# A change to a kernel

A Trainium2 kernel in Tile for eight cores. Each change is traced through the code before it is run; then its result is given, and at the end why.

## The inputs

From the reference program:

~~~python
kernel_name = 'mk_adaln_d1_jaxref_r8_b2a806'
~~~

The reference program's inputs, by name, type and shape, before any split over the cores:

~~~text
L0_attn_hidden_states: bfloat16 [2, 512, 512]
L0_attn_Wq: bfloat16 [512, 4096]
L0_attn_bq: bfloat16 [4096]
L0_attn_Wk: bfloat16 [512, 1024]
L0_attn_bk: bfloat16 [1024]
L0_attn_Wv: bfloat16 [512, 1024]
L0_attn_bv: bfloat16 [1024]
L0_attn_Wo: bfloat16 [4096, 512]
L0_attn_bo: bfloat16 [512]
L0_ffn_gate_w: bfloat16 [8, 512]
L0_ffn_base_w: bfloat16 [512, 512]
L0_ffn_base_b: bfloat16 [512]
L0_ffn_lora_A: bfloat16 [8, 16, 512]
L0_ffn_lora_B: bfloat16 [8, 512, 16]
L0_c: bfloat16 [2, 512]
L0_wmod: bfloat16 [512, 3072]
~~~

## The kernel

This version passes the check below.

~~~python
import contextlib
import numpy as np
import ml_dtypes
import concourse.bass as bass
import concourse.tile as tile
from concourse import mybir
from concourse.libnrt import (
    PhysicalAddress,
    get_dma_mask_from_physical,
    logical_to_physical_core_id,
)
BF = mybir.dt.bfloat16
F32 = mybir.dt.float32
ACTF = mybir.ActivationFunctionType
ALU = mybir.AluOpType
AX = mybir.AxisListType
ENG = mybir.EngineType
EPS = 1e-5
NH = 8
QS = 128.0 ** -0.5
BIG = 3.0e38
def input_shard_spec():
    hd = ("core_b", "hbm")
    return {
        "L0_attn_hidden_states": ("core_a", None, None),
        "L0_c": ("core_a", None),
        "L0_attn_Wq": (None, hd),
        "L0_attn_bq": (hd,),
        "L0_attn_Wk": (None, hd),
        "L0_attn_bk": (hd,),
        "L0_attn_Wv": (None, hd),
        "L0_attn_bv": (hd,),
        "L0_attn_Wo": (hd, None),
    }
def _tables():
    half = 64
    inv = 1.0 / 10000.0 ** (np.arange(half, dtype=np.float32) / half)
    ang = np.arange(512, dtype=np.float32)[None, :] * inv[:, None].astype(np.float32)
    c, s = np.cos(ang), np.sin(ang)
    bf = ml_dtypes.bfloat16
    ident = np.eye(128, dtype=np.float32)
    mask = np.where(np.arange(128)[None, :] <= np.arange(128)[:, None], 0.0, 1e30)
    cs = np.concatenate([np.concatenate([c, c]), np.concatenate([s, -s])], axis=1)
    mk = np.concatenate([np.zeros((128, 384)), mask], axis=1)
    return ident.astype(bf), cs.astype(bf), mk.astype(bf)
def kernel(tc, ins, outs):
    nc = tc.nc
    x, out = ins["L0_attn_hidden_states"], outs[0]
    ident_np, cs_np, mask_np = _tables()
    ident_d = nc.inline_tensor(ident_np, name="ident_d")
    cs_d = nc.inline_tensor(cs_np, name="cs_d")
    mask_d = nc.inline_tensor(mask_np, name="mask_d")
    with contextlib.ExitStack() as st:
        cst = st.enter_context(tc.sbuf_pool(name="cst", bufs=1))
        wk = st.enter_context(tc.sbuf_pool(name="wk", bufs=3))
        pw = st.enter_context(tc.sbuf_pool(name="pw", bufs=4))
        sm = st.enter_context(tc.sbuf_pool(name="sm", bufs=4))
        pss = st.enter_context(tc.psum_pool(name="pss", bufs=3))
        pst = st.enter_context(tc.psum_pool(name="pst", bufs=2))
        psa = st.enter_context(tc.psum_pool(name="psa", bufs=1))
        cpb = psa.tile([128, 512], F32, name="cpb")
        acc = [psa.tile([128, 2, 256], F32, name=f"acc{n}") for n in range(2)]
        def tp_half():
            return pst.tile([128, 512], BF, name="tp")
        pid = nc.sync.partition_id()
        xt = cst.tile([128, 4, 512], BF, name="xt")
        xi = x[0].rearrange("(i p) d -> p i d", p=128)
        c_rows = cst.tile([4, 128], BF, name="c_rows")
        ident = cst.tile([128, 128], BF, name="ident")
        wm1 = cst.tile([128, 4, 1024], BF, name="wm1")
        cs = cst.tile([128, 1024], BF, name="cs")
        maskt = cst.tile([128, 512], BF, name="maskt")
        wkt = cst.tile([128, 4, 256], BF, name="wkt")
        wqt = cst.tile([128, 4, 1024], BF, name="wqt")
        wvt = cst.tile([128, 4, 256], BF, name="wvt")
        b_rows = cst.tile([20, 128], BF, name="b_rows")
        wmod_v = ins["L0_wmod"].rearrange("(k p) n -> p k n", p=128)
        wq_v = ins["L0_attn_Wq"].rearrange("(k p) n -> p k n", p=128)
        nc.sync.dma_start(out=xt[:, 0, :], in_=xi[:, 0])
        nc.scalar.dma_start(out=c_rows[:], in_=ins["L0_c"][0].rearrange("(k p) -> k p", p=128))
        nc.scalar.dma_start(out=ident[:], in_=ident_d[:, :])
        nc.sync.dma_start(out=xt[:, 1, :], in_=xi[:, 1])
        nc.sync.dma_start(out=xt[:, 2:4, :], in_=xi[:, 2:4])
        nc.scalar.dma_start(out=wm1[:, :, 0:512], in_=wmod_v[:, :, 0:512])
        nc.sync.dma_start(out=wm1[:, :, 512:1024], in_=wmod_v[:, :, 512:1024])
        nc.sync.dma_start(out=wkt[:], in_=ins["L0_attn_Wk"].rearrange("(k p) n -> p k n", p=128))
        nc.sync.dma_start(out=wqt[:, :, 0:256], in_=wq_v[:, :, 0:256])
        nc.sync.dma_start(out=cs[:], in_=cs_d[:, :])
        nc.sync.dma_start(out=wvt[:], in_=ins["L0_attn_Wv"].rearrange("(k p) n -> p k n", p=128))
        for name, lo, n in (("L0_attn_bq", 0, 8), ("L0_attn_bk", 8, 2), ("L0_attn_bv", 10, 2),
                            ("L0_attn_bo", 12, 4), ("L0_ffn_base_b", 16, 4)):
            nc.gpsimd.dma_start(out=b_rows[lo:lo + n, :], in_=ins[name].rearrange("(k p) -> k p", p=128))
        nc.gpsimd.dma_start(out=maskt[:], in_=mask_d[:, :])
        nc.sync.dma_start(out=wqt[:, :, 256:1024], in_=wq_v[:, :, 256:1024])
        wot = cst.tile([128, 8, 512], BF, name="wot")
        nc.sync.dma_start(out=wot[:], in_=ins["L0_attn_Wo"].rearrange("(h p) n -> p h n", p=128))
        wm2 = cst.tile([128, 4, 2048], BF, name="wm2")
        nc.sync.dma_start(out=wm2[:], in_=wmod_v[:, :, 1024:3072])
        bw = cst.tile([128, 4, 512], BF, name="bw")
        nc.sync.dma_start(out=bw[:], in_=ins["L0_ffn_base_w"].rearrange("(o p) d -> p o d", p=128))
        la = cst.tile([128, 512], BF, name="la")
        nc.sync.dma_start(out=la[:], in_=ins["L0_ffn_lora_A"].rearrange("e r d -> (e r) d"))
        gw = cst.tile([8, 512], BF, name="gw")
        nc.sync.dma_start(out=gw[:], in_=ins["L0_ffn_gate_w"][:, :])
        lb = cst.tile([128, 4, 8, 16], BF, name="lb")
        for o in range(4):
            nc.sync.dma_start(out=lb[:, o], in_=ins["L0_ffn_lora_B"].rearrange("e (o p) r -> p o e r", p=128)[:, o])
        xo = cst.tile([128, 512], BF, name="xo")
        for g in range(2):
            nc.sync.dma_start(out=xo[g * 64:(g + 1) * 64, :],
                              in_=x[0, bass.ds((pid % 4) * 64 + (256 if g == 0 else 0), 64), :])
        C, S = cs[:, 0:512], cs[:, 512:1024]
        epst = cst.tile([128, 1], F32, name="epst")
        nc.vector.memset(epst[:], EPS)
        oneb = cst.tile([128, 128], BF, name="oneb")
        nc.vector.memset(oneb[:], 1.0 / 512.0)
        nc.scalar.preload_act_table_set("natural_log_exp_and_others")
        tx = [cst.tile([128, 4, 4, 64], BF, name=f"tx{g}") for g in range(2)]
        rx = [cst.tile([128, 4, 4, 64], BF, name=f"rx{g}") for g in range(2)]
        ysend = [cst.tile([64, 512], BF, name=f"ysend{g}") for g in range(2)]
        yall = [cst.tile([64, 8, 512], BF, name=f"yall{g}") for g in range(2)]
        ms = tc.manual_schedule()
        ms.__enter__()
        mv = cst.tile([128, 4, 2], F32, name="mv")
        rs = cst.tile([128, 4], F32, name="rs")
        silT = cst.tile([128, 4], BF, name="silT")
        xn = cst.tile([128, 4, 512], BF, name="xn")
        hT = cst.tile([128, 4, 512], BF, name="hT")
        def stats(i):
            stt = sm.tile([128, 6], F32, name="stt")
            nc.vector.bn_stats(stt[:], xt[:, i, :])
            nc.vector.bn_aggr(mv[:, i, :], stt[:])
        def rstd(i):
            nc.scalar.activation(rs[:, i:i + 2], mv[:, i:i + 2, 1], ACTF.Ln, bias=epst[:])
            nc.scalar.activation(rs[:, i:i + 2], rs[:, i:i + 2], ACTF.Exp, scale=-0.5)
        def norm(i):
            nc.vector.tensor_scalar(xn[:, i, :], xt[:, i, :], mv[:, i, 0:1], rs[:, i:i + 1],
                                    ALU.subtract, ALU.mult)
        def warm(n):
            for _ in range(n):
                nc.tensor.matmul(cpb[:, 0:128], lhsT=oneb[:], rhs=oneb[:], start=True, stop=True)
        hps = [pss.tile([128, 2, 512], BF, name="ps") for _ in range(2)]
        def xtrans(i):
            for k in range(4):
                nc.tensor.transpose(hps[k // 2][:, k % 2, i * 128:(i + 1) * 128],
                                    xn[:, i, k * 128:(k + 1) * 128], ident[:])
        warm(30)
        cT = tp_half()
        nc.tensor.transpose(cT[:, 0:4], c_rows[:], ident[0:4, 0:4])
        warm(16)
        e_c = sm.tile([128, 4], F32, name="e_c")
        nmr = cst.tile([128, 1], F32, name="nmr")
        nc.scalar.activation(e_c[:], cT[:, 0:4], ACTF.Exp, scale=-1.0)
        stats(0)
        stats(1)
        rstd(0)
        stats(2)
        stats(3)
        rstd(2)
        nc.vector.tensor_scalar_add(e_c[:], e_c[:], 1.0)
        nc.vector.reciprocal(e_c[:], e_c[:])
        nc.vector.tensor_tensor(silT[:], cT[:, 0:4], e_c[:], ALU.mult)
        norm(0)
        nc.vector.scalar_tensor_tensor(nmr[:], mv[:, 2, 0:1], -1.0, rs[:, 2:3], ALU.mult, ALU.mult)
        nc.scalar.activation(xn[:, 2, :], xt[:, 2, :], ACTF.Identity, bias=nmr[:], scale=rs[:, 2:3])
        norm(1)
        norm(3)
        warm(12)
        xtrans(0)
        xtrans(1)
        mod_ps = pss.tile([128, 8], F32, name="ps")
        for j in range(8):
            for k in range(4):
                nc.tensor.matmul(mod_ps[:, j:j + 1], lhsT=wm1[:, k, j * 128:(j + 1) * 128],
                                 rhs=silT[:, k:k + 1], start=(k == 0), stop=(k == 3))
        xtrans(3)
        xtrans(2)
        sa = cst.tile([128, 4], F32, name="sa")
        ca1 = cst.tile([128, 4], F32, name="ca1")
        nc.vector.tensor_copy(sa[:], mod_ps[:, 0:4])
        nc.vector.tensor_scalar_add(ca1[:], mod_ps[:, 4:8], 1.0)
        for k in range(4):
            tp = hps[k // 2][:, k % 2, :]
            if k < 2:
                nc.vector.tensor_scalar(hT[:, k, :], tp, ca1[:, k:k + 1], sa[:, k:k + 1], ALU.mult, ALU.add)
            else:
                nc.scalar.activation(hT[:, k, :], tp, ACTF.Identity, bias=sa[:, k:k + 1], scale=ca1[:, k:k + 1])
        bp = tp_half()
        nc.tensor.transpose(bp[:, 0:20], b_rows[:], ident[0:20, 0:20])
        bT = cst.tile([128, 20], F32, name="bT")
        nc.vector.tensor_copy(bT[:], bp[:, 0:20])
        bqs = cst.tile([128, 8], F32, name="bqs")
        nc.vector.tensor_scalar_mul(bqs[:], bT[:, 0:8], -QS)
        ms.__exit__(None, None, None)
        region = []
        def manual(*engines):
            if region:
                region.pop().__exit__(None, None, None)
            if engines:
                region.append(tc.manual_schedule(engines=set(engines)))
                region[0].__enter__()
        manual(ENG.PE, ENG.Pool)
        kr = cst.tile([128, 2, 512], BF, name="kr")
        qr = cst.tile([128, NH, 512], BF, name="qr")
        vt = cst.tile([128, 4, 2, 128], BF, name="vt")
        def rope(dst, ps, bias, scale, fast):
            qb = wk.tile([128, 512], BF, name="qb")
            t1 = wk.tile([128, 512], BF, name="t1")
            t2 = wk.tile([128, 512], BF, name="t2")
            e = nc.vector if fast else nc.gpsimd
            def first():
                nc.scalar.activation(qb[:], ps, ACTF.Identity, bias=bias, scale=scale)
                e.tensor_tensor(t1[:], qb[:], C, ALU.mult)
            def second():
                nc.vector.tensor_tensor(t2[0:64, :], qb[64:128, :], S[64:128, :], ALU.mult)
                nc.vector.tensor_tensor(t2[64:128, :], qb[0:64, :], S[0:64, :], ALU.mult)
                e.tensor_tensor(dst, t1[:], t2[:], ALU.add)
            return [first, second]
        def proj(wt, col):
            ps = pss.tile([128, 512], F32, name="ps")
            for k in (0, 2, 1, 3):
                nc.tensor.matmul(ps[:], lhsT=wt[:, k, col:col + 128], rhs=hT[:, k, :],
                                 start=(k == 0), stop=(k == 3))
            return ps
        def proj_k(g, fast=False):
            ps = proj(wkt, g * 128)
            return rope(kr[:, g, :], ps[:], bT[:, 8 + g:9 + g], 1.0, fast)
        def proj_q(h, fast=False):
            ps = proj(wqt, h * 128)
            return rope(qr[:, h, :], ps[:], bqs[:, h:h + 1], -QS, fast)
        def proj_v(i2):
            ps = pss.tile([128, 512], F32, name="ps")
            for i in (2 * i2, 2 * i2 + 1):
                for k in range(4):
                    nc.tensor.matmul(ps[:, (i % 2) * 256:(i % 2 + 1) * 256],
                                     lhsT=hT[:, k, i * 128:(i + 1) * 128], rhs=wvt[:, k, :],
                                     start=(k == 0), stop=(k == 3))
            nc.scalar.copy(vt[:, 2 * i2:2 * i2 + 2, :, :], ps[:].rearrange("p (i g n) -> p i g n", i=2, g=2))
        mdx = cst.tile([128, 16], F32, name="mdx")
        gb2 = cst.tile([128, 4], F32, name="gb2")
        gabo = cst.tile([128, 4], F32, name="gabo")
        gbb = cst.tile([128, 4], F32, name="gbb")
        bwT = cst.tile([128, 4, 512], BF, name="bwT")
        lgT = cst.tile([128, 4, 136], BF, name="lgT")
        lbT = cst.tile([128, 512], BF, name="lbT")
        xr = cst.tile([128, 4, 128], F32, name="xr")
        gbv = cst.tile([128, 4], F32, name="gbv")
        cbs = cst.tile([128, 4, 33], BF, name="cbs")
        nc.gpsimd.memset(cbs[:], 0.0)
        one1 = cst.tile([33, 128], BF, name="one1")
        nc.gpsimd.memset(one1[:], 1.0)
        rowb = cst.tile([33, 512], BF, name="rowb")
        rowg = cst.tile([33, 136], BF, name="rowg")
        ga2 = cst.tile([64, 136], F32, name="ga2")
        mp = cpb[:, 272:288]
        def mod2_mm(part):
            for j in range(part * 4, part * 4 + 4):
                for k in range(4):
                    nc.tensor.matmul(mp[:, j:j + 1], lhsT=wm2[:, k, j * 128:(j + 1) * 128],
                                     rhs=silT[:, k:k + 1], start=(k == 0), stop=(k == 3))
        def mod2():
            sg = sm.tile([128, 16], F32, name="sg")
            ab = sm.tile([128, 16], F32, name="ab")
            nc.vector.tensor_scalar(sg[:], mp, 0.0, 0.5, ALU.is_ge, ALU.subtract)
            nc.vector.tensor_scalar_mul(ab[:], mp, -1.0)
            nc.vector.tensor_tensor(ab[:], ab[:], mp, ALU.max)
            nc.vector.tensor_scalar(ab[:], ab[:], 0.25, 2.0, ALU.max, ALU.mult)
            nc.vector.tensor_tensor(mdx[:], ab[:], sg[:], ALU.mult)
            nc.vector.tensor_copy(mdx[:, 4:8], mp[:, 4:8])
            nc.vector.tensor_scalar_add(mdx[:, 8:12], mp[:, 8:12], 1.0)
            nc.vector.tensor_scalar_mul(gb2[:], mdx[:, 12:16], 2.0)
            nc.vector.tensor_copy(cbs[:, :, 0], mdx[:, 8:12])
            nc.vector.tensor_copy(cbs[:, :, 32], mdx[:, 4:8])
            nc.vector.tensor_tensor(gabo[:], mdx[:, 0:4], bT[:, 12:16], ALU.mult)
            nc.vector.tensor_tensor(gbb[:], mdx[:, 12:16], bT[:, 16:20], ALU.mult)
        def gb_fold(o):
            lbo = lb[:, o].rearrange("p e r -> p (e r)")
            if o < 2:
                nc.vector.tensor_scalar_mul(bw[:, o, :], bw[:, o, :], mdx[:, 12 + o:13 + o])
                nc.vector.tensor_scalar_mul(lbo, lbo, gb2[:, o:o + 1])
            else:
                nc.gpsimd.tensor_tensor(bw[:, o, :], bw[:, o, :], mdx[:, 12 + o:13 + o].broadcast_to([128, 512]),
                                        ALU.mult)
                nc.gpsimd.tensor_tensor(lbo, lbo, gb2[:, o:o + 1].broadcast_to([128, 128]), ALU.mult)
        later = []
        def const_tp():
            return pst.tile([128, 512], BF, name="tp")
        def const_bw(k):
            tp = const_tp()
            for o in range(4):
                nc.tensor.transpose(tp[:, o * 128:(o + 1) * 128], bw[:, o, k * 128:(k + 1) * 128], ident[:])
            later.append(lambda: nc.vector.tensor_copy(bwT[:, k, :], tp[:]))
        def const_lora():
            tp = pst.tile([128, 544], BF, name="tp")
            for k in range(4):
                nc.tensor.transpose(tp[:, k * 128:(k + 1) * 128], la[:, k * 128:(k + 1) * 128], ident[:])
                nc.tensor.transpose(tp[:, 512 + k * 8:520 + k * 8], gw[:, k * 128:(k + 1) * 128], ident[0:8, 0:8])
            def rest():
                nc.scalar.copy(lgT[:, :, 0:128], tp[:, 0:512].rearrange("p (k e) -> p k e", k=4))
                nc.scalar.copy(lgT[:, :, 128:136], tp[:, 512:544].rearrange("p (k e) -> p k e", k=4))
            later.append(rest)
        def const_lb():
            tp = const_tp()
            for o in range(4):
                nc.tensor.transpose(tp[:, o * 128:(o + 1) * 128], lb[:, o].rearrange("p e r -> p (e r)"), ident[:])
            later.append(lambda: nc.vector.tensor_copy(lbT[:], tp[:]))
        def const_rowg():
            tp = pst.tile([128, 136], F32, name="tp")
            for k in range(4):
                nc.tensor.matmul(tp[0:33, :], lhsT=cbs[:, k, :], rhs=lgT[:, k, :], start=(k == 0), stop=(k == 3))
            later.append(lambda: nc.vector.tensor_copy(rowg[:], tp[0:33, :]))
        def const_rowb():
            tp = pst.tile([128, 512], F32, name="tp")
            for k in range(4):
                nc.tensor.matmul(tp[0:33, :], lhsT=cbs[:, k, :], rhs=bwT[:, k, :], start=(k == 0), stop=(k == 3))
            later.append(lambda: nc.scalar.copy(rowb[:], tp[0:33, :]))
        def const_rep():
            tp = pst.tile([128, 144], F32, name="tp")
            nc.tensor.matmul(tp[0:64, 0:136], lhsT=one1[32:33, 0:64], rhs=rowg[32:33, :], start=True, stop=True)
            for o in range(4):
                nc.tensor.matmul(tp[:, 136 + o:137 + o], lhsT=rowb[32:33, o * 128:(o + 1) * 128],
                                 rhs=one1[32:33, 0:1], start=True, stop=True)
            def rest():
                nc.vector.tensor_copy(ga2[:], tp[0:64, 0:136])
                nc.vector.tensor_tensor(gbv[:], tp[:, 136:140], gbb[:], ALU.add)
            later.append(rest)
        def const_x():
            tp = const_tp()
            for k in range(4):
                nc.tensor.transpose(tp[:, k * 128:(k + 1) * 128], xo[:, k * 128:(k + 1) * 128], ident[:])
            def rest():
                for k in range(4):
                    nc.scalar.activation(xr[:, k, :], tp[:, k * 128:(k + 1) * 128], ACTF.Identity,
                                         bias=gabo[:, k:k + 1])
            later.append(rest)
        class Unit:
            def __init__(self, h, tiles, grp):
                self.h, self.tiles, self.grp = h, tiles, grp
            def scores(self):
                h, g = self.h, self.h // 4
                n = len(self.tiles)
                self.off = [0] * n
                for a in range(1, n):
                    self.off[a] = self.off[a - 1] + (self.tiles[a - 1] + 1) * 128
                self.tot = self.off[-1] + (self.tiles[-1] + 1) * 128
                self.nm = sm.tile([128, 2], F32, name="nm")
                self.sl = sm.tile([128, 2], F32, name="sl")
                self.pr = pw.tile([128, 512], BF, name="pr")
                self.sp = pss.tile([128, 512], F32, name="ps")
                for a, i in enumerate(self.tiles):
                    L = (i + 1) * 128
                    nc.tensor.matmul(self.sp[:, self.off[a]:self.off[a] + L],
                                     lhsT=qr[:, h, i * 128:(i + 1) * 128], rhs=kr[:, g, 0:L],
                                     start=True, stop=True)
            def softmax(self):
                for a, i in enumerate(self.tiles):
                    L = (i + 1) * 128
                    s = self.sp[:, self.off[a]:self.off[a] + L]
                    nc.vector.tensor_tensor_reduce(s, s, maskt[:, 512 - L:512], 1.0, BIG, ALU.add, ALU.min,
                                                   self.nm[:, a:a + 1])
                for a, i in enumerate(self.tiles):
                    L = (i + 1) * 128
                    o = self.off[a]
                    nc.scalar.activation(self.pr[:, o:o + L], self.sp[:, o:o + L], ACTF.Exp, scale=-1.0,
                                         bias=self.nm[:, a:a + 1], accum_out=self.sl[:, a:a + 1])
            def norm(self):
                n = len(self.tiles)
                nc.vector.reciprocal(self.sl[:, 0:n], self.sl[:, 0:n])
                for a, i in enumerate(self.tiles):
                    p = self.pr[:, self.off[a]:self.off[a] + (i + 1) * 128]
                    nc.vector.tensor_scalar_mul(p, p, self.sl[:, a:a + 1])
            def transp_mm(self):
                self.tp = pst.tile([128, 512], BF, name="tp")
                self.pt = pw.tile([128, 512], BF, name="pt")
                at = [0, 1, 2, 3] if len(self.tiles) == 1 else [1, 2, 0]
                for j in range(self.tot // 128):
                    nc.tensor.transpose(self.tp[:, at[j] * 128:(at[j] + 1) * 128],
                                        self.pr[:, j * 128:(j + 1) * 128], ident[:])
            def transp_evac(self):
                nc.vector.tensor_copy(self.pt[:, 0:self.tot], self.tp[:, 0:self.tot])
            def pv(self):
                h, g = self.h, self.h // 4
                self.cp = cpb[:, 0:256]
                if len(self.tiles) == 1:
                    i = self.tiles[0]
                    for j in range(i + 1):
                        nc.tensor.matmul(self.cp[:, (i % 2) * 128:(i % 2 + 1) * 128], lhsT=vt[:, j, g, :],
                                         rhs=self.pt[:, j * 128:(j + 1) * 128], start=(j == 0), stop=(j == i))
                else:
                    nc.tensor.matmul(self.cp, lhsT=vt[:, 0, g, :], rhs=self.pt[:, 0:256], start=True, stop=False)
                    nc.tensor.matmul(self.cp[:, 128:256], lhsT=vt[:, 1, g, :], rhs=self.pt[:, 256:384],
                                     start=False, stop=True)
        ctx = {}
        def ctx_evac(u):
            g = u.h // 4
            c = wk.tile([128, 256], BF, name="ctx")
            nc.scalar.activation(c[:], u.cp, ACTF.Identity, bias=bT[:, 10 + g:11 + g])
            ctx[u.h] = c
        def wo(h):
            for n in range(4):
                nc.tensor.matmul(acc[n // 2][:, n % 2, :], lhsT=wot[:, h, n * 128:(n + 1) * 128], rhs=ctx[h][:],
                                 start=(h == 0 and n % 2 == 0), stop=(h == NH - 1 and n % 2 == 1))
        def acc_evac(g):
            for n in range(4):
                src = acc[n // 2][:, n % 2, :].rearrange("p (j t) -> p j t", j=4)
                if n < 2:
                    nc.scalar.activation(tx[g][:, :, n, :], src, ACTF.Copy, scale=mdx[:, n:n + 1])
                else:
                    nc.vector.tensor_scalar_mul(tx[g][:, :, n, :], src, mdx[:, n:n + 1])
        with tc.collective(replica_groups=[list(range(8))], sems=5,
                           shared_outs=[r[:] for r in rx] + [y[:] for y in yall]) as cc:
            def arms():
                for arm in tc.SwitchCoreId([ENG.Pool]):
                    chip = arm.logical - arm.logical % 8
                    yield arm, arm.logical % 8, [
                        logical_to_physical_core_id(chip + r, arm.node_id_4) for r in range(8)]
            def dst_of(arm, phys, ap, sem):
                pa = PhysicalAddress.from_phys(phys, node_id=arm.node_id_4)
                return bass.Dst(ap, rid=pa.rid, pnc=pa.pnc, write_sem=sem.sem)
            def exchange(g):
                for arm, me, phys in arms():
                    b, s = me // 4, me % 4
                    cc.remote_dma_fused([
                        bass.RemoteDMATransfer(
                            dma_engine_mask=0xF << (4 * (s ^ j)), src=tx[g][:, j],
                            dst=dst_of(arm, phys[4 * b + j], rx[g][:, s], cc.sems[g]))
                        for j in range(4)])
                cc.wait_inc(cc.sems[g], 16, acquire=[rx[g][:]])
            def y_sem(g, me):
                return cc.sems[2 + g + (me >= 4 and g)]
            def send_y(g):
                for arm, me, phys in arms():
                    if me:
                        cc.remote_dma_fused([bass.RemoteDMATransfer(
                            dma_engine_mask=get_dma_mask_from_physical(phys[me], phys[0]), src=ysend[g][:],
                            dst=dst_of(arm, phys[0], yall[g][:, me], y_sem(g, me)))])
            def wait_y(g, ranks=range(1, 8)):
                for arm, me, phys in arms():
                    if not me:
                        cc.wait_inc(y_sem(g, ranks[0]), sum(
                            get_dma_mask_from_physical(phys[r], phys[0]).bit_count() for r in ranks),
                            acquire=[yall[g][:, ranks[0]:ranks[-1] + 1]])
            def chain(g):
                tok = slice(g * 64, (g + 1) * 64)
                xp = pst.tile([128, 4, 64], F32, name="tp")
                for s in range(4):
                    nc.tensor.matmul(xp[:].rearrange("p k t -> p (k t)"), lhsT=ident[:],
                                     rhs=rx[g][:, s].rearrange("p k t -> p (k t)"), start=(s == 0), stop=(s == 3))
                x1 = sm.tile([128, 4, 64], BF, name="x1")
                nc.vector.tensor_tensor(x1[:], xp[:], xr[:, :, tok], ALU.add)
                sq = sm.tile([128, 4, 64], BF, name="sq")
                nc.vector.tensor_tensor(sq[:], x1[:], x1[:], ALU.mult)
                def bck(ap):
                    return ap.rearrange("p (k o) -> p k o", o=1).broadcast_to([128, 4, 64])
                x1s = sm.tile([128, 4, 64], BF, name="x1s")
                nc.vector.tensor_tensor(x1s[:], x1[:], bck(mdx[:, 8:12]), ALU.mult)
                x1c = sm.tile([128, 4, 64], BF, name="x1c")
                nc.gpsimd.tensor_tensor(x1c[:], x1[:], bck(gbv[:]), ALU.add)
                yield
                stp = pst.tile([128, 128], F32, name="tp")
                for k in range(4):
                    nc.tensor.matmul(stp[0:64, 0:1], lhsT=x1[:, k, :], rhs=oneb[:, 0:1], start=(k == 0), stop=(k == 3))
                for k in range(4):
                    nc.tensor.matmul(stp[0:1, 64:128], lhsT=oneb[:, 0:1], rhs=x1[:, k, :],
                                     start=(k == 0), stop=(k == 3))
                for k in range(4):
                    nc.tensor.matmul(stp[0:64, 1:2], lhsT=sq[:, k, :], rhs=oneb[:, 0:1], start=(k == 0), stop=(k == 3))
                rp = pss.tile([64, 512], F32, name="ps")
                for k in range(4):
                    nc.tensor.matmul(rp[:, k * 128:(k + 1) * 128], lhsT=x1c[:, k, :], rhs=ident[:],
                                     start=(k == 0), stop=(k == 3))
                nm = sm.tile([64, 1], F32, name="nm_")
                nc.vector.tensor_scalar_mul(nm[:], stp[0:64, 0:1], -1.0)
                epm = sm.tile([64, 1], F32, name="epm")
                nc.vector.tensor_scalar(epm[:], stp[0:64, 0:1], nm[:], EPS, ALU.mult, ALU.add)
                rstd = sm.tile([64, 1], F32, name="rstd")
                nc.scalar.activation(rstd[:], stp[0:64, 1:2], ACTF.Ln, bias=epm[:])
                nc.scalar.activation(rstd[:], rstd[:], ACTF.Exp, scale=-0.5)
                nmr_ = sm.tile([1, 64], BF, name="nmr_")
                nc.vector.tensor_scalar_mul(nmr_[:], stp[0:1, 64:128], -1.0)
                rr = sm.tile([64, 512], F32, name="rr")
                nc.scalar.copy(rr[:], rp[:])
                yield
                gp = pss.tile([128, 136], F32, name="ps")
                for k in range(4):
                    nc.tensor.matmul(gp[0:64, :], lhsT=x1s[:, k, :], rhs=lgT[:, k, :], start=(k == 0), stop=False)
                nc.tensor.matmul(gp[0:64, :], lhsT=nmr_[:], rhs=rowg[0:1, :], start=False, stop=True)
                yb = pss.tile([64, 512], F32, name="ps")
                for k in range(4):
                    nc.tensor.matmul(yb[:], lhsT=x1s[:, k, :], rhs=bwT[:, k, :], start=(k == 0), stop=False)
                nc.tensor.matmul(yb[:], lhsT=nmr_[:], rhs=rowb[0:1, :], start=False, stop=True)
                lg = sm.tile([64, 8], F32, name="lg")
                nc.vector.scalar_tensor_tensor(lg[:], gp[0:64, 128:136], rstd[:], ga2[:, 128:136], ALU.mult, ALU.add)
                low = sm.tile([64, 128], F32, name="low")
                nc.vector.scalar_tensor_tensor(low[:], gp[0:64, 0:128], rstd[:], ga2[:, 0:128], ALU.mult, ALU.add)
                m8 = sm.tile([64, 8], F32, name="m8")
                nc.vector.max(m8[:], lg[:])
                nm1 = sm.tile([64, 1], F32, name="nm1")
                nc.vector.tensor_scalar_mul(nm1[:], m8[:, 0:1], -1.0)
                ex = sm.tile([64, 8], F32, name="ex")
                nc.scalar.activation(ex[:], lg[:], ACTF.Exp, bias=nm1[:])
                def bcr(ap):
                    return ap.rearrange("p (e o) -> p e o", o=1).broadcast_to([64, 8, 16])
                ml = sm.tile([64, 8, 16], F32, name="ml")
                nc.vector.scalar_tensor_tensor(ml[:], bcr(lg[:]), m8[:, 1:2], low[:].rearrange("p (e r) -> p e r", e=8),
                                               ALU.is_ge, ALU.mult)
                lw = sm.tile([64, 8, 16], BF, name="lw")
                nc.vector.tensor_tensor(lw[:], ml[:], bcr(ex[:]), ALU.mult)
                yield
                tp = tp_half()
                nc.tensor.transpose(tp[:, 0:64], lw[:].rearrange("p e r -> p (e r)"), ident[0:64, 0:64])
                lwT = sm.tile([128, 64], BF, name="lwT")
                nc.scalar.copy(lwT[:], tp[:, 0:64])
                wg = sm.tile([64, 8], F32, name="wg")
                ws = sm.tile([64, 1], F32, name="ws")
                nc.vector.scalar_tensor_tensor(wg[:], lg[:], m8[:, 1:2], ex[:], ALU.is_ge, ALU.mult, accum_out=ws[:])
                rb = sm.tile([64, 512], F32, name="rb")
                nc.vector.scalar_tensor_tensor(rb[:], yb[:], rstd[:], rr[:], ALU.mult, ALU.add)
                nc.vector.reciprocal(ws[:], ws[:])
                yield
                yl = pss.tile([64, 512], F32, name="ps")
                nc.tensor.matmul(yl[:], lhsT=lwT[:], rhs=lbT[:], start=True, stop=True)
                nc.vector.scalar_tensor_tensor(ysend[g][:], yl[:], ws[:], rb[:], ALU.mult, ALU.add)
                send_y(g)
            adds = []
            def flush():
                for f in list(adds):
                    f.pop(0)()
                    if not f:
                        adds.remove(f)
            adds.append(proj_k(0, True))
            flush()
            adds.append(proj_q(0, True))
            flush()
            adds.append(proj_k(1))
            flush()
            proj_v(0)
            adds.append(proj_q(1, True))
            flush()
            proj_v(1)
            adds.append(proj_q(2))
            flush()
            manual(ENG.PE, ENG.Pool, ENG.DVE, ENG.Activation)
            ua = [Unit(h, [i], 0) for h in range(NH) for i in (3, 2)]
            ub = [Unit(h, [1, 0], 1) for h in range(NH)]
            units = ua + ub
            NU = len(units)
            units[0].scores()
            chA = None
            def consts(t):
                for o in {8: (0, 2), 9: (1, 3)}.get(t, ()):
                    gb_fold(o)
                if t == 10:
                    const_lora()
                if 11 <= t < 15:
                    const_bw(t - 11)
                if t == 15:
                    const_lb()
                if t == 16:
                    const_x()
                if t == 17:
                    const_rowg()
                if t == 18:
                    const_rowb()
                if t == 20:
                    const_rep()
            def last_of_head(t):
                return 0 <= t < NU and units[t].tiles[0] != 3
            def loop(t):
                if last_of_head(t - 4):
                    ctx_evac(units[t - 4])
                if t + 1 < NU:
                    units[t + 1].scores()
                if 0 <= t - 2 < NU:
                    units[t - 2].transp_mm()
                if 0 <= t - 3 < NU:
                    units[t - 3].pv()
                consts(t)
                if t < NU:
                    units[t].softmax()
                if 0 <= t - 1 < NU:
                    units[t - 1].norm()
                if 0 <= t - 2 < NU:
                    units[t - 2].transp_evac()
                flush()
                while later:
                    later.pop(0)()
                for u in {20: (), 21: units[16:18]}.get(t, units[max(t - 4, 0):max(t - 3, 0)]):
                    if u.tiles[0] != 3:
                        wo(u.h)
                        if u.h == NH - 1:
                            acc_evac(u.grp)
                            exchange(u.grp)
                if t % 2 == 0 and t // 2 + 3 < NH:
                    adds.append(proj_q(t // 2 + 3))
                if 3 <= t < 7:
                    mod2_mm(t - 3)
                if t == 6:
                    later.append(mod2)
            for t in range(NU):
                loop(t)
            manual(ENG.PE, ENG.Pool)
            ch = [chain(0), chain(1)]
            loop(NU)
            next(ch[0])
            loop(NU + 1)
            next(ch[0])
            loop(NU + 2)
            next(ch[0])
            loop(NU + 3)
            next(ch[0])
            warm(4)
            next(ch[0], None)
            manual(ENG.PE, ENG.Pool, ENG.DVE, ENG.Activation)
            warm(4)
            next(ch[1])
            warm(4)
            next(ch[1])
            wait_y(0)
            for _ in ch[1]:
                pass
            wait_y(1, range(1, 4))
            wait_y(1, range(4, 8))
        manual()
        ov = out.rearrange("b (g s p) d -> g p b s d", g=2, p=64)
        for arm in tc.SwitchCoreId([ENG.SP, ENG.Activation]):
            if arm.logical % 8 == 0:
                for g in range(2):
                    o = ov[1 - g]
                    nc.sync.dma_start(out=o[:, 0, 0], in_=ysend[g][:])
                    (nc.scalar if g else nc.sync).dma_start(out=o[:, 0, 1:4], in_=yall[g][:, 1:4])
                    nc.sync.dma_start(out=o[:, 1], in_=yall[g][:, 4:8])
~~~

## The check

Each version is built for the chip and then run in the instruction-level simulator with its race detector on. The run must end, and the outputs must be finite and agree with the reference within bounds. A version can fail by a data race, a semaphore race, a deadlock, NaN or inf, wrong values, a read of memory that it has not written, or a refusal by the build. The simulator fills memory that was never written with NaN and refuses most reads of bytes that still belong to an earlier tile. Tile gives a tile its slot at its first write; tiles of one tag take their slots in the order in which the code first writes them, while other ready work may be reordered; a deadlock over slots is found when the kernel is built. The race detector takes semaphore waits and drains, with what follows from them, as order. Queue order serves between TensorE's matmuls and transposes, except in the row-tile case below; on another engine it does not order a compute instruction's write after an earlier compute instruction's read, whatever the distance. It also counts as data races, when nothing orders them, two engines on one PSUM bank and 32-partition quadrant, reads included; two matmuls from different row tiles of one tiling mode into one bank and quadrant; and two Pool instructions in which different Q7 cores both read or both write the same 16 partitions, the cores being counted from each operand's start partition. A wait on an engine's compute instruction covers its earlier compute instructions. Most reads of SBUF or PSUM bytes last written under another tensor's name are refused, padding included.

## Change 1, to the kernel above

~~~diff
--- before.py
+++ after.py
@@ -289,7 +289,7 @@
             tp = const_tp()
             for o in range(4):
                 nc.tensor.transpose(tp[:, o * 128:(o + 1) * 128], bw[:, o, k * 128:(k + 1) * 128], ident[:])
-            later.append(lambda: nc.vector.tensor_copy(bwT[:, k, :], tp[:]))
+            later.append(lambda: (nc.scalar.copy if k % 2 else nc.vector.tensor_copy)(bwT[:, k, :], tp[:]))
         def const_lora():
             tp = pst.tile([128, 544], BF, name="tp")
             for k in range(4):
@@ -329,9 +329,10 @@
             for k in range(4):
                 nc.tensor.transpose(tp[:, k * 128:(k + 1) * 128], xo[:, k * 128:(k + 1) * 128], ident[:])
             def rest():
-                for k in range(4):
-                    nc.scalar.activation(xr[:, k, :], tp[:, k * 128:(k + 1) * 128], ACTF.Identity,
-                                         bias=gabo[:, k:k + 1])
+                xo_t = wk.tile([128, 4, 128], BF, name="qb")
+                nc.scalar.copy(xo_t[:].rearrange("p k t -> p (k t)"), tp[:])
+                nc.gpsimd.tensor_tensor(xr[:], xo_t[:], gabo[:].rearrange("p (k o) -> p k o", o=1)
+                                        .broadcast_to([128, 4, 128]), ALU.add)
             later.append(rest)
         class Unit:
             def __init__(self, h, tiles, grp):
@@ -377,7 +378,8 @@
                     nc.tensor.transpose(self.tp[:, at[j] * 128:(at[j] + 1) * 128],
                                         self.pr[:, j * 128:(j + 1) * 128], ident[:])
             def transp_evac(self):
-                nc.vector.tensor_copy(self.pt[:, 0:self.tot], self.tp[:, 0:self.tot])
+                copy = nc.scalar.copy if self.tiles == [2] else nc.vector.tensor_copy
+                copy(self.pt[:, 0:self.tot], self.tp[:, 0:self.tot])
             def pv(self):
                 h, g = self.h, self.h // 4
                 self.cp = cpb[:, 0:256]
@@ -548,15 +550,15 @@
             units[0].scores()
             chA = None
             def consts(t):
-                for o in {8: (0, 2), 9: (1, 3)}.get(t, ()):
+                for o in {7: (0, 2), 8: (1, 3)}.get(t, ()):
                     gb_fold(o)
-                if t == 10:
+                if t == 9:
                     const_lora()
-                if 11 <= t < 15:
-                    const_bw(t - 11)
+                if 10 <= t < 14:
+                    const_bw(t - 10)
+                if t == 14:
+                    const_lb()
                 if t == 15:
-                    const_lb()
-                if t == 16:
                     const_x()
                 if t == 17:
                     const_rowg()
~~~

### Trace

1. The diff, hunk by hunk.
- `const_bw`: the copy of `tp` (PSUM tag `tp`) into `bwT[:, k, :]` goes to ScalarE for odd k and stays on VectorE for even k.
- `const_x`: four ScalarE activations with bias `gabo` become one ScalarE copy into a new tile `xo_t` (pool `wk`, tag `qb`, [128, 4, 128] BF), then a Pool add of `gabo` broadcast, into `xr`.
- `transp_evac`: for `tiles == [2]` the copy of `self.tp` to `self.pt` goes to ScalarE.
- `consts`: `gb_fold` moves from t = 8, 9 to t = 7, 8; `const_lora` from 10 to 9; `const_bw` from 11..14 to 10..13; `const_lb` from 15 to 14; `const_x` from 16 to 15. `const_rowg`, `const_rowb` and `const_rep` stay at 17, 18 and 20.

2. `const_bw`. The operands are `tp`, a [128, 512] BF PSUM tile, and `bwT[:, k, :]`, 512 bf16 in SBUF. ScalarE may read PSUM at any dtype, as the Trainium skill's page "PSUM — Partial Sum Buffer" states, and the output is in SBUF. The lambda binds `k` and `tp` as arguments and locals of each `const_bw(k)` call, so each deferred lambda keeps its own pair. The parity is decided when the lambda runs, with that k. This place is sound.

3. `const_x` and the slot for `qb`. `rope` allocates `qb` as [128, 512] BF, 1024 bytes per partition; `xo_t` is 4·128·2 = 1024 bytes, so the tag does not grow. `proj_q(t // 2 + 3)` is appended at t = 0, 2, 4, 6, 8, giving heads 3 to 7; the last is flushed in two parts at t = 9 and 10. Is a `qb` still pending when `xo_t` is first written at t = 15? None is: the last rope ends at t = 10, and the slots free in turn over three buffers.

4. `const_x`, legality. The Pool add reads `xo_t` (SBUF, bf16), a broadcast of `gabo` (SBUF, F32), and writes `xr` (SBUF, F32); none is in PSUM. The rearranged `xo_t` is a [128, 512] view that matches `tp[:]`. All operands start at partition 0, so Q7 cores stay on their own 16 partitions. `xr` is first read by `chain(0)`, long after; Tile records that dependency. `gabo` is written in `mod2`, and whether that precedes t = 15 is settled by step 6: it runs at t = 7. The rounding of `xo_t` is nil, because `xo` is BF and the transpose passes the values unchanged.

5. `transp_evac`. For a unit with `tiles == [2]`, `self.off = [0]`, `self.tot` = 384, so 384 elements of `self.tp` go to `self.pt[:, 0:384]`. The transposes for a one-tile unit use `at = [0, 1, 2, 3]`, and j runs 0..2, so exactly those 384 columns were written. Units with `[3]` (512 columns) and `[1, 0]` (384 columns) keep VectorE. The reader `pv` at the next trip takes `self.pt[:, j * 128:...]` for j ≤ 2. Could queue order on the manual ScalarE queue close a cycle? In loop(t) the copy for unit t − 2 stands after the Exp of unit t, and depends on PE transposes issued before those and on `norm` of the previous trip; Exp of unit t depends on scores issued a trip earlier. Nothing on that chain waits for the copy itself, so no cycle forms.

6. The earlier schedule. Who writes `mdx` and `gb2` before `gb_fold` reads them? The writer is `mod2`, through `nc.vector.tensor_tensor(mdx[:], ab[:], sg[:], ALU.mult)` and `nc.vector.tensor_scalar_mul(gb2[:], mdx[:, 12:16], 2.0)`. It is queued by `if t == 6:` / `later.append(mod2)`, which stands at the end of `loop`, after `while later:` / `later.pop(0)()`. The trips run as follows.
- loop(3) to loop(6): `mod2_mm(0)` to `mod2_mm(3)` at the end of each trip fill `mp` columns 0..15.
- loop(6): `later` is drained first; then `mod2` is appended and left there.
- loop(7): `consts(7)` comes before `units[t].softmax()` and before `while later:`. It now calls `gb_fold(0)` and `gb_fold(2)`. Only afterwards, in the same trip, does `later.pop(0)()` run `mod2`.
- loop(8): `gb_fold(1)` and `gb_fold(3)`, after `mod2`.

In the former schedule the first `gb_fold` was at loop(8), one trip after `mod2` ran.

7. Could anything earlier have written those bytes? `mdx` is allocated by `cst.tile([128, 16], F32, name="mdx")` and `gb2` likewise; neither has a memset. The only writes to either stand in `mod2`, and no other line before loop(7) touches them. So `gb_fold(0)`, `nc.vector.tensor_scalar_mul(bw[:, o, :], bw[:, o, :], mdx[:, 12 + o:13 + o])`, reads `mdx[:, 12:13]` before its first write in program order, and so does the Pool form for o = 2 with `mdx[:, 14:15]`.

8. Could the reordering of ready work rescue it? The dependencies follow program order, so a read ahead of the write gets no wait on that write; the later write would be made to wait for the read instead. The region at that point is `manual(ENG.PE, ENG.Pool, ENG.DVE, ENG.Activation)`, and the VectorE fold is written before the VectorE work of `mod2`. The order is fixed in the wrong direction on every schedule.

9. The other shifts. `const_bw(0)` at t = 10 follows all four folds (7 and 8). `const_lora` at 9 needs only `la`, `gw` and `ident`. `const_lb` at 14 follows the `lb` folds. `lgT` and `bwT` are complete by t = 13, before 17 and 18. Each trip still allocates at most one constant `tp` beside the unit's own, over two buffers, evacuated in the same trip. These hold.

10. Weighing. The hunks of steps 2 to 5 hold on the printed lines. The fault is in the moved `gb_fold` at t = 7: a read of `mdx` and `gb2` that no line has written, certain and not dependent on timing. The tile would have no slot from a write, and its bytes would be either unwritten fill or another tile's. The natural first report is a read of unwritten memory; a NaN carried into `bw`, or a refusal at build for a tile without a slot, are the lesser possibilities.

Verdict before the run: it reads memory that it has not written, or goes out of bounds (chance of passing: 3 in 100).

### Result

The version read memory that it had not written, or went out of bounds.

~~~text
concourse.bass_interp.WorkerFailure: Worker process crashed during simulation: 1 (exit code 1), 2 (exit code 1), 3 (exit code 1), 4 (exit code 1), 5 (exit code 1), 6 (exit code 1), 7 (exit code 1), 8 (exit code 1)
Worker 1 raised RuntimeError: Attempt to read data for sbuf tensor mdx_344 (id: 51) accessed memory that's uninitialized
(The other workers' errors are in this exception's `raised`, and on stderr.)
~~~

## Trying a fix

Steps 6 and 7 found this fault: the tensor `mdx_344` of worker 1's message is the tile `mdx`, which `gb_fold(0)` and `gb_fold(2)` read at t = 7, ahead of `mod2` in that trip. The other workers' texts are not printed. Folding at t = 8 and 9 supplies the order for `gb2` too.

~~~diff
--- before.py
+++ after.py
@@ -551,5 +551,5 @@
             chA = None
             def consts(t):
-                for o in {7: (0, 2), 8: (1, 3)}.get(t, ()):
+                for o in {8: (0, 2), 9: (1, 3)}.get(t, ()):
                     gb_fold(o)
                 if t == 9:
~~~

`mod2` is drained in loop(7), so both folds now follow the writes of `mdx` and `gb2`. `const_bw(0)` at t = 10 still follows all four folds, and `const_lora` at t = 9 reads only `la`, `gw` and `ident`. The margin between the last fold and the first transpose shrinks to one trip, which keeps program order. The ScalarE copies and the Pool add were not reached by the failed run and carry the remaining risk, which is small. Chance of passing: 92 in 100.

The patched version passed the check.

The run confirms that folding after `mod2` clears the read; the patched version was not run on a chip. It is a cure, and gives up the one-trip-earlier fold. Draining `mod2` ahead of `consts(t)` in `loop(7)` is another place. The forecast's "were not reached by the failed run" is false of the ScalarE copies in `transp_evac`: unit 1's stands in `loop(3)`, and the Pool and VectorE queues reach either fold only after work that depends on it.

## Why change 1 failed

Tile builds dependencies in program order, so a read written ahead of a tile's first write gets no wait for that write, and the check refuses most reads of memory never written, this one included. In the passing kernel the first fold stood at trip 8, one trip after `mod2` drained. Whether the VectorE or the Pool fold read first is not named. By the code, a chip would scale `bw` and `lb` slices by whatever the SBUF held, giving wrong outputs; not run on a chip.

The trace in hindsight. Steps 6 and 7 decided it. The failing run settles step 10's doubt between a read of unwritten memory, a carried NaN and a build refusal.

Step 9 holds: its "Each trip still allocates at most one constant `tp` beside the unit's own" recounts correctly for trips 9 to 15, 17, 18 and 20. Its fold trips, "(7 and 8)", become 8 and 9 in the patched version, still ahead of `const_bw(0)` at 10. Steps 2 to 5 agree with the patched version, which keeps those edits and passed.

To carry over. When work is moved to an earlier trip of a software-pipelined loop, find the trip in which its producer is actually issued, counting deferred lists such as `later` at their drain point rather than at the append, and compare positions within that trip.
